# A change to a kernel

A Trainium2 kernel in raw Bass. Each change is traced through the code before it is run; then its result is given, and at the end why.

## The inputs

From the reference program:

~~~python
kernel_name = 'mk_audio_tower_d1_tok_audfeat768_r4_405c2b'
~~~

The reference program's inputs, by name, type and shape:

~~~text
x: float32 [4, 1024, 192]
L0_tok_w_dw: float32 [192, 1, 7]
L0_tok_b_dw: float32 [192]
L0_tok_w_pw: float32 [192, 192, 1]
L0_tok_b_pw: float32 [192]
L0_tok_gamma: float32 [192]
L0_tok_beta: float32 [192]
L0_attn_Wq: float32 [192, 192]
L0_attn_Wk: float32 [192, 192]
L0_attn_Wv: float32 [192, 192]
L0_attn_Wo: float32 [192, 192]
L0_ffn_Wg: float32 [192, 8]
L0_ffn_bg: float32 [8]
L0_ffn_W1: float32 [8, 192, 768]
L0_ffn_b1: float32 [8, 768]
L0_ffn_W2: float32 [8, 768, 192]
L0_ffn_b2: float32 [8, 192]
L0_ffn_Wv: float32 [192]
L0_ffn_bv: float32 []
L0_ffn_Wm: float32 [192]
L0_ffn_bm: float32 []
L0_ffn_Wo: float32 [2, 192]
L0_ffn_bo: float32 [192]
L0_ffn_bk_scale: float32 []
~~~

## The kernel

This version passes the check below. Parts that the changes do not touch are left out, as marked.

~~~python
from contextlib import ExitStack
import concourse.bass as bass
from concourse import mybir
P = 128
F32 = mybir.dt.float32
I32 = mybir.dt.int32
BF16 = mybir.dt.bfloat16
ALU = mybir.AluOpType
ACT = mybir.ActivationFunctionType
AX = mybir.AxisListType.X
B, S, D = 4, 1024, 192
DC = D // 2
DL = D - 128
TAPS = 7
HALO = TAPS // 2
N = S // 2
NT = N // P
TT = B * NT
NC = D // 2 + 1
NS = D // 2 - 1
NF = NT // 2
QT = N // 4
HEADS, HD = 12, 16
QUAD = 32
HG = HEADS // 4
HR = HD + 1
HC4 = 4 * HR
PARTS = 3
Q_PART = ((0,), (1,), (2,), (0, 1))
K_PART = ((0, 1), (0, 1), (0, 1), (2,))
FOUR = len(Q_PART)
STACK_LOADS = 2 * FOUR
PAIRS = HEADS // 2
def pair_units(j, g):
    return [(j, tuple(range(4 * g + 2 * i, 4 * g + 2 * i + 2))) for i in range(2)]
GROUPS = [pair_units(0, g) for g in range(HG)]
for g in range(HG):
    GROUPS += [[(j, tuple(range(4 * g, 4 * g + 4)))] for j in (3, 2)] + [pair_units(1, g)]
UNITS = [unit for group in GROUPS for unit in group]
NU = len(UNITS)
LAST_OF_HEADS = [max(n for n, (j, heads) in enumerate(UNITS) if heads[0] // 4 == g) for g in range(HG)]
E, HID = 8, 768
HC = HID // P
UPS = HC // 2
SLOT_TILES = TT + E - 1
EARLY = TT - NT
SURE = -(-(EARLY * P - E * (P - 1)) // P)
PASSES = (slice(0, EARLY), slice(EARLY, TT))
KEEP = int(N * (1.0 - 0.6))
LCH = 32
CH = N // LCH
GR = 4
SL = LCH // GR
LEVELS = CH.bit_length() - 1
GROUP_SCALE = 2.0 ** -7
EPS_LN = 1e-5
EPS_ATTN = 2e-12
V_MAX, CLAMP = 3.0, 10.0
MAGIC = float(0x5F3759DF)
RSQRT_ROUNDS = 3
class Steps:
    def __init__(self, eng, sem):
        self.eng, self.sem, self.count = eng, sem, 0
    def mark(self, ins):
        ins.then_inc(self.sem, 1)
        self.count += 1
        return ins
    def settle(self, but=0):
        self.eng.wait_ge(self.sem, self.count - but)
    def then(self, ins):
        self.mark(ins)
        self.settle()
def ahead(eng, sem, value):
    if not (isinstance(value, int) and value <= 0):
        eng.wait_ge(sem, value)
def build(nc, t):
    with ExitStack() as ctx:
        def sb(name, shape, dt=F32):
            return ctx.enter_context(nc.sbuf_tensor(name, shape, dt))
        def sem(name):
            return ctx.enter_context(nc.semaphore(name))
        ring = [ctx.enter_context(nc.psum_tensor(f"ring{i}", [P, 2, 512], F32)) for i in range(2)]
        att_all = ctx.enter_context(nc.psum_tensor("att", [P, HG, 512], F32))
        att = [att_all[:, i, :] for i in range(HG)]
        misc = ctx.enter_context(nc.psum_tensor("misc", [P, 512], F32))
        def squares(u):
            j, heads = UNITS[u]
            return (prob if len(heads) == 2 else prob4)[:, u % 4, :, 0:N - P * j]
        def turn_bank(b):
            return ring[b % 2] if b < B - 1 else att_all[:, 0:2, :]
        def slots_bank(i, slot):
            return ring[1][:, slot, :] if isinstance(i, int) and i < 2 else att[slot]
        ring4 = [r[:, :, :].rearrange("p a (b n) -> p (a b) n", b=2) for r in ring]
        wdw = sb("wdw", [P, 2, TAPS])
        vec2 = sb("vec2", [P, 2, 2])
        wpw = sb("wpw", [P, 2, D])
        dft_c = sb("dft_c", [P, 2, D])
        gamma = sb("gamma", [P, D])
        beta = sb("beta", [P, D])
# ... lines 100 to 129 left out
        def of_parity(ap, h):
            return ap.rearrange("p (n four) -> p n four", four=4)[:, :, 2 * h:2 * h + 2]
        def in_pairs(ap):
            return ap.rearrange("p (n two) -> p n two", two=2)
        def rows_of(h):
            return slice(DL * h, DL * h + DL)
        w1b_area = sb("w1b", [P, E * HID])
# ... lines 137 to 145 left out
        conv = wide[:, 0:S].rearrange("p (h n) -> p h n", h=2)
# ... lines 147 to 155 left out
        HALF = N // 2
        PACKED = N + HALF
        def long_tokens(ap, h):
            return ap[:, HALF * h:HALF * h + HALF]
        def short_tokens(ap, h):
            return ap[DL * h:DL * h + DL, N:PACKED]
# ... lines 162 to 164 left out
        def parts_in(area, first):
            return [area[:, first + i * HALF:first + (i + 1) * HALF].bitcast(BF16) for i in range(PARTS)]
        assert 2 * PARTS * HALF <= 2 * HID
        q_parts, k_parts, s_parts = parts_in(q_area, 0), parts_in(k_area, 0), parts_in(q_area, PARTS * HALF)
# ... lines 169 to 183 left out
        h_all = sb("h_all", [P, TT, D])
        x2_all = sb("x2_all", [P, TT, D])
        stats = sb("stats", [P, NT, 6])
        mv = sb("mv", [P, NT, 2])
        nx = sb("nx", [P, NT])
        ny = sb("ny", [P, NT])
# ... lines 190 to 264 left out
        def dram(name, shape, dt=F32):
            return nc.dram_tensor(name, shape, dt, kind="Internal").ap()
        part_dram = [dram(f"{n}_parts", (PARTS, HD, HEADS, N), BF16) for n in "qk"]
# ... lines 268 to 278 left out
        s_wa = sem("attention_weights_loaded")
# ... lines 280 to 292 left out
        q1_ready, q2_ready, q3_ready = sem("q_part1"), sem("q_part2"), sem("q_part3")
        k1_ready, k2_ready, k3_ready = sem("k_part1"), sem("k_part2"), sem("k_part3")
        q_rest, k_rest, s_rest = sem("q_rest"), sem("k_rest"), sem("short_rest")
        s1_ready, s2_ready, s3_ready = sem("short_part1"), sem("short_part2"), sem("short_part3")
        s_part_out = [sem("q_parts_stored"), sem("k_parts_stored")]
        s_stack = sem("stacks_loaded")
# ... lines 299 to 301 left out
        v_copied = sem("v_copied")
# ... lines 303 to 317 left out
        t2_done, t2_copied = sem("x2_transposed"), sem("x2T_copied")
        lg_done = sem("logits_done")
# ... lines 320 to 348 left out
        CONV = [(wdw, "w_dw"), (vec2, "vec2"), (ident, "ident")]
        FRONT = [(wpw, "w_pw"), (dft_c, "dft_c"), (cos_n, "cos_n"), (sin_n, "sin_n")]
        ATTN = [(gamma, "gamma"), (beta, "beta"), (wq, "wq"), (wk, "wk"), (wv, "wv"),
                (wo, "wo"), (pick, "pick"), (sel, "sel"), (pref, "pref"), (steps, "steps"), (ones, "ones")]
        MOE = [(tri_strict, "tri_strict"), (rev, "rev"), (thr, "thr"), (tidx, "tidx"), (wgm, "wgm"),
               (wvrow, "wvrow"), (bvcol, "bvcol"), (onecol, "onecol"), (scale3, "scale3"), (token_row, "token_row"),
               (lane_tab, "lane_tab"), (dump_tab, "dump_tab"),
               (b1t, "b1t")]
        TILE_PAIRS = (SLOT_TILES - 1) // 2
        LAST_PAIR = TILE_PAIRS - 1
        assert SLOT_TILES % 2 == 1
        IN_DRAM = SLOT_TILES - 2
        assert SURE == 5 and SURE % 2 == 1
        TAPS_EARLY = 5
        WARM_START, WARM_CONV, WARM_FOLD = 26, 26, 20
        WARM_PROJECT, WARM_EXPERTS, WARM_FEATURES, WARM_ROWS = 56, 32, 14, 10
        def order(front, project, attend):
            front(0)
            project(0)
            front(1)
            attend(0)
            project(1)
            for b in range(1, B):
                if b + 1 < B:
                    front(b + 1)
                attend(b)
                if b + 1 < B:
                    project(b + 1)
        def load_rows(eng, dst, dram_, parts):
            if len(parts) == 1:
                src = dram_[parts[0]].rearrange("d h n -> d (h n)")[:, None, :].to_broadcast([HD, 2, HEADS * N])
            else:
                src = dram_[0:2].rearrange("i d h n -> d i (h n)")
            eng.dma_start(dst.rearrange("p h n -> p (h n)"), src).then_inc(s_stack, 16)
        def store_parts(eng, b, h, parts, ready):
            if b > 0:
                eng.wait_ge(s_stack, 16 * STACK_LOADS * b)
            for i in range(PARTS):
                rows = part_dram[h][i].rearrange("d h n -> (d h) n")
                eng.wait_ge(ready[i], b + 1)
                eng.dma_start(rows[0:P, :], parts[i]).then_inc(s_part_out[h], 16)
                eng.wait_ge((s1_ready, s2_ready, s3_ready)[i], b + 1)
                eng.dma_start(rows[P:D, :], s_parts[i][rows_of(h), :]).then_inc(s_part_out[h], 16)
        def store_out(eng, odd):
            for i in range(2):
                for b in range(odd, B, 2):
                    eng.wait_ge(out_ready, B * i + b + 1)
                    first = NT * b + 2 * i
                    eng.dma_start(t["out"][P * first:P * first + 2 * P, :].rearrange("(n p) d -> p n d", p=P),
                                  h_all[:, first:first + 2, :]).then_inc(s_out, 16)
        @block.sync
        def _(sp):
            def load(dst, name, s):
                sp.dma_start(dst if isinstance(dst, bass.AP) else dst[:], t[name]).then_inc(s, 16)
            def load_x(b):
                if b > 0:
                    sp.wait_ge(tap_sums_done, min(b, 2))
                    sp.wait_ge(conv_done, 2 * b)
                sp.dma_start(xin[:, 0, HALO:HALO + S], t["x"][b, 0:P, :]).then_inc(s_x, 16)
                for h in range(2):
                    first = HALO - 2 * h
                    sp.dma_start(xin[rows_of(h), 1, first:first + S], t["x"][b, P:D, :]).then_inc(s_x, 16)
            load_x(0)
            for dst, name in FRONT:
                load(dst, name, s_wf)
            for dst, name in ATTN:
                load(dst, name, s_wa)
            load_x(1)
            def front(b):
                if 0 < b < B - 1:
                    sp.wait_ge(s_stack, 16 * STACK_LOADS * b)
                    load_x(b + 1)
            def project(b):
                store_parts(sp, b, 0, q_parts, (q1_ready, q2_ready, q3_ready))
                sp.wait_ge(s_part_out[0], 16 * 2 * PARTS * (b + 1))
                if b > 0:
                    sp.wait_ge(s_done, NU * b)
                for j, parts in enumerate(Q_PART):
                    load_rows(sp, q_stack[j::FOUR, :, :], part_dram[0], parts)
            def save_x2(b):
                sp.wait_ge(x2_ready, b + 1)
                rows = x2_dram[N * b:N * b + N, :].rearrange("(n p) d -> p n d", p=P)
                tiles = slice(NT * b, NT * b + NT)
                sp.dma_start(rows[:, :, 0:D], x2_all[:, tiles, :]).then_inc(s_saved, 16)
                sp.dma_start(rows[:, :, D:2 * P], x2_all[:, tiles, P:D]).then_inc(s_saved, 16)
            def attend(b):
                if b > 0:
                    save_x2(b - 1)
# ... lines 437 to 444 left out
            sp.wait_ge(conv_done, 2 * B)
            sp.wait_ge(s_stack, 16 * STACK_LOADS * B)
            sp.dma_start(w2[:], t["w2"]).then_inc(s_w2, 16)
            sp.wait_ge(s_done, NU * B)
# ... lines 449 to 483 left out
        def _(pool):
            minus_one = pool.to_reg(-1.0)
            nc.gpsimd.memset(idle[:], 0.0).then_inc(idle_zeroed, 1)
            nc.gpsimd.memset(xin[:, :, 0:HALO - 2], 0.0).then_inc(pool_step, 1)
            nc.gpsimd.memset(xin[:, 0, HALO - 2:HALO], 0.0).then_inc(pool_step, 1)
            nc.gpsimd.memset(xin[:, :, HALO + S:], 0.0).then_inc(zeroed, 1)
            nc.gpsimd.memset(va[:], 0.0).then_inc(pool_step, 1)
            pool.wait_ge(pool_step, 3)
            nc.gpsimd.memset(va[:, :, :, HD:HD + 1], 1.0).then_inc(zeroed, 1)
            def front(b):
                pass
            def project(b):
                store_parts(pool, b, 1, k_parts, (k1_ready, k2_ready, k3_ready))
            def attend(b):
                if b == B - 1:
                    pool.wait_ge(v_done, B)
                    nc.gpsimd.memset(xnT[DC:DC + 1, 1, :], 1.0).then_inc(ones_rows, 1)
                    pool.wait_ge(q3_ready, B)
                    pool.wait_ge(k3_ready, B)
                    pool.wait_ge(k2_ready, B)
                    nc.gpsimd.memset(x2T[DC:DC + 1, 1, :], 1.0).then_inc(ones_rows, 1)
                for n in range(NU):
                    pool.wait_ge(sq_done, NU * b + n + 1)
                    diag = squares(n)[:, :, 0:P]
                    nc.gpsimd.affine_select(diag, diag, [[0, len(UNITS[n][1])], [1, P]], ALU.is_ge, minus_one,
                                            base=0, channel_multiplier=-1).then_inc(p_ready, 1)
            order(front, project, attend)
            def gather(i, slot):
                if i == 0:
                    pool.wait_ge(s_saved, 32 * (B - 1))
                    pool.wait_ge(slots_named, 1)
                    pool.wait_ge(back_done, 2 * B)
                if i == SURE:
                    pool.wait_ge(s_saved, 32 * B)
                    pool.wait_ge(slots_named, 2)
                ahead(pool, xst_done, i - 1)
                known = x2_dram[0:N * (B - 1 if i < SURE else B), :]
                nc.gpsimd.indirect_dma_start(xs[slot], None, known,
                                             bass.IndirectOffsetOnAxis(source_i[:, i:i + 1], 0)).then_inc(s_xs[slot], 16)
            def store_slots(i, slot):
                if i == IN_DRAM:
                    pool.wait_ge(s_lane, 16)
                if i == SURE:
                    pool.wait_ge(slots_named, 2)
                pool.wait_ge(vc_ready, i + 1)
                nc.gpsimd.indirect_dma_start(ffn_dram, bass.IndirectOffsetOnAxis(target_i[:, i:i + 1], 0),
                                             ys[slot], None).then_inc(s_ys[slot], 16)
            for i in range(SURE):
                gather(i, i % 2)
            pool.wait_ge(s_vzero, 16)
            for i in range(SLOT_TILES):
                store_slots(i, i % 2)
# ... lines 536 to 538 left out
        def _(act):
            def front(b):
                act.wait_ge(col_done, 2 * b + 1)
                if b > 0:
                    act.wait_ge(row_done, b)
                else:
                    act.wait_ge(gh_zeroed, 1)
                nc.scalar.activation(gh[0:1, 0, D:D + NC], ring[1][0:1, 1, 0:NC], ACT.Copy).then_inc(gh_copied, 1)
                act.wait_ge(col_done, 2 * b + 2)
                nc.scalar.activation(gh[:, :, 0:D], ring[0][:, :, 0:D], ACT.Copy).then_inc(gh_copied, 1)
                if b > 0:
                    prefixes(b - 1)
                act.wait_ge(row_done, b + 1)
                if b > 0:
                    act.wait_ge(xn_ready, b)
                    act.wait_ge(xt_done, 2 * b)
                nc.scalar.activation(y[:, 0:2, 0:NC], ring4[1][:, 0:2, NS:D], ACT.Copy).then_inc(a_copied, 1)
                nc.scalar.activation(xn[:, 0:2, 0:NS], ring4[1][:, 0:2, 0:NS], ACT.Copy).then_inc(a_copied, 1)
            def attend(b):
                if b == B - 1:
                    for done in range(B - 1):
                        turned(done)
                if b == 0:
                    act.wait_ge(s_wa, 16 * len(ATTN))
                for n in range(NU):
                    j, heads = UNITS[n]
                    act.wait_ge(s_done, NU * b + n + 1)
                    if n == 0 and b > 0:
                        act.wait_ge(wo_done, b)
                    if n >= 4 or b > 0:
                        act.wait_ge(av_done, NU * b + n - 3)
                    bank = (ring if len(heads) == 2 else ring4)[n % 2]
                    nc.scalar.activation(squares(n), bank[:, :, 0:N - P * j], ACT.Square,
                                         bias=ones[:, 0:1], scale=0.25).then_inc(sq_done, 1)
                    if b == B - 1 and n == 3:
                        exponents(0)
            def sums(b):
                for g in range(HG):
                    act.wait_ge(av_done, NU * b + LAST_OF_HEADS[g] + 1)
                    if g == 0 and b > 0:
                        act.wait_ge(tok_done, 2 * b)
                    nc.scalar.activation(oT[:, g, :], att[g], ACT.Copy).then_inc(ot_copied, 1)
            def turned_back(b):
                act.wait_ge(back_done, 2 * b + 2)
                nc.scalar.activation(att_T, ring_packed[0], ACT.Copy).then_inc(back_copied, 1)
            def project(b):
                if b == 0:
                    copy_taps(1)
                if b > 0:
                    act.wait_ge(v_done, b)
                for c in range(2):
                    act.wait_ge(xt_done, 2 * b + c + 1)
                    nc.scalar.activation((xn_long, xn_short)[c], ring[0][:, c, :], ACT.Copy).then_inc(xt_copied, 1)
                if b > 0:
                    sums(b - 1)
                for source, total, into, ready, freed in (
                        (q_done, q_sum, q_parts, q1_ready, s_part_out[0]), (q_done, k_sum, k_parts, k1_ready, s_part_out[1]),
                        (k_done, s_sum, s_parts, s1_ready, s_part_out[1])):
                    act.wait_ge(source, b + 1)
                    if b > 0:
                        act.wait_ge(freed, 16 * 2 * PARTS * b)
                    nc.scalar.activation(into[0], total, ACT.Copy).then_inc(ready, 1)
                for left, into, left_ready, ready in ((q_left, q_parts, q_rest, q2_ready), (k_left, k_parts, k_rest, k2_ready),
                                                      (s_left, s_parts, s_rest, s2_ready)):
                    act.wait_ge(left_ready, b + 1)
                    nc.scalar.activation(into[1], left, ACT.Copy).then_inc(ready, 1)
                act.wait_ge(v_done, b + 1)
                if b == 0:
                    act.wait_ge(zeroed, 2)
                else:
                    act.wait_ge(av_done, NU * b)
                nc.scalar.activation(va[:, :, :, 0:HD],
                                     ring4[1][:, :, 0:D].rearrange("p t (h d) -> p t h d", d=HD),
                                     ACT.Copy).then_inc(v_copied, 1)
                if b > 0:
                    turned_back(b - 1)
                    act.wait_ge(s_done, NU * b)
                act.wait_ge(s_part_out[1], 16 * 2 * PARTS * (b + 1))
                for j, parts in enumerate(K_PART):
                    load_rows(act, k_stack[j::FOUR, :, :], part_dram[1], parts)
                if b == B - 1:
                    prefixes(b)
            def prefixes(b):
                act.wait_ge(pre_done, b + 1)
                nc.scalar.activation(pref[0:NT, :], misc[0:NT, 2 * P:2 * P + HG * HC4], ACT.Copy
                                     ).then_inc(pre_copied, 1)
# ... lines 625 to 629 left out
            def copy_taps(n):
                act.wait_ge(tap_sums_done, n + 1)
                nc.scalar.activation(conv_s, att[n], ACT.Identity, bias=vec2[:, 0, 1:2]).then_inc(tap_sums_copied, 1)
            copy_taps(0)
            def exponents(n):
                act.wait_ge(nd_ready, n + 1)
                nc.scalar.activation(ex[:, PASSES[n], :], ex[:, PASSES[n], :], ACT.Exp).then_inc(ex_ready, 1)
            def turned(b):
                act.wait_ge(t2_done, b + 1)
                if b == 0:
                    act.wait_ge(k3_ready, B)
                if b >= 2:
                    act.wait_ge(lg_done, b - 1)
                nc.scalar.activation((xnT, x2T)[b % 2][0:DC, :, :], turn_bank(b)[0:DC, :, :],
                                     ACT.Copy).then_inc(t2_copied, 1)
# ... lines 645 to 648 left out
            def copy_slots(i, slot):
                act.wait_ge(xst_done, i + 1)
                ahead(act, up_done, i - 1)
                nc.scalar.activation(xsT[slot][:], slots_bank(i, slot)[:, 0:2 * P].rearrange("p (c n) -> p c n", c=2),
                                     ACT.Copy).then_inc(xst_copied, 1)
            def gelu(i, slot):
                act.wait_ge(w1_fetched, 3 * i + 3)
                act.wait_ge(up_done, i + 1)
                ahead(act, dn_done, i - 1)
                for c in range(HC):
                    nc.scalar.activation(hT[slot][:, c, :], ring[slot][:, c % 2, P * (c // 2):P * (c // 2) + P],
                                         ACT.Gelu_apprx_tanh, bias=b1_col[slot][:, c:c + 1]
                                         ).then_inc(gelu_done, 1)
            def pair(i, last=False):
                gelu(2 * i + 1, 1)
                copy_slots(2 * i + 2, 0)
                gelu(2 * i + 2, 0)
                if not last:
                    copy_slots(2 * i + 3, 1)
# ... lines 668 to 682 left out
        def _(dve):
            st = Steps(dve, dve_step)
            def convolve(b, halves=(0, 1), some=range(TAPS)):
                dve.wait_ge(s_x, 48 * (b + 1))
                if b == 0:
                    dve.wait_ge(s_wc, 16 * len(CONV))
                if b > 0:
                    dve.wait_ge(pw_done, 2 * b)
# ... lines 691 to 699 left out
                        if tap == 0:
                            ins = nc.vector.tensor_scalar(dst, src, w, vec2[:, 0, c:c + 1], ALU.mult, ALU.add)
                        else:
                            st.settle(but=len(chains) - 1)
                            ins = nc.vector.scalar_tensor_tensor(dst, src, w, dst, ALU.mult, ALU.add)
                        st.mark(ins)
                if TAPS - 1 in some:
                    st.settle()
                    nc.vector.tensor_scalar(nz[:, 0:1], nz[:, 0:1], 1.0, None, ALU.mult).then_inc(conv_done, len(halves))
            def layernorm(src, dst):
                for i in range(NT):
                    st.mark(nc.vector.bn_stats(stats[:, i, :], src(i)))
                st.settle()
                for i in range(NT):
                    st.mark(nc.vector.bn_aggr(mv[:, i, :], stats[:, i, :]))
                st.settle()
                st.then(nc.vector.tensor_scalar(nx[:], mv[:, :, 1], EPS_LN, None, ALU.add))
                st.then(nc.vector.tensor_scalar(ny[:].bitcast(I32), nx[:].bitcast(I32), -0.5, MAGIC,
                                                ALU.mult, ALU.add))
                for _ in range(RSQRT_ROUNDS):
                    st.then(nc.vector.tensor_tensor(nz[:], ny[:], ny[:], ALU.mult))
                    st.then(nc.vector.scalar_tensor_tensor(nz[:], nz[:], -0.5, nx[:], ALU.mult, ALU.mult))
                    st.then(nc.vector.scalar_tensor_tensor(ny[:], nz[:], 1.5, ny[:], ALU.add, ALU.mult))
                for i in range(NT):
                    st.mark(nc.vector.tensor_scalar(dst(i), src(i), mv[:, i, 0:1], ny[:, i:i + 1],
                                                    ALU.subtract, ALU.mult))
                st.settle()
            def pool(b):
                V = nc.vector
                even_n = N // 2
                def gather(into, bank, c):
                    st.then(V.tensor_reduce(into, bank, AX, ALU.max))
                    st.then(V.tensor_scalar(into, into, vec2[:, 1, c:c + 1], 0.0, ALU.add, ALU.max))
                def fold(of, low, high, h):
                    near, far = of[:, 0:P], of[:, even_n - h:even_n - h - P:-1]
                    V.tensor_tensor(low, near, far, ALU.add).then_inc(pool_done, 1)
                    V.tensor_tensor(high[:, 1 - h:], near[:, 1 - h:], far[:, 1 - h:], ALU.subtract).then_inc(pool_done, 1)
                dve.wait_ge(pw_done, 2 * b + 1)
                if b > 0:
# ... lines 739 to 746 left out
            def untangle(b):
                dve.wait_ge(row_done, b + 1)
                if b > 0:
                    dve.wait_ge(xt_done, 2 * b)
                st.mark(nc.vector.tensor_copy(y[:, 2:4, 0:NC], ring4[1][:, 2:4, NS:D]))
                nc.vector.tensor_copy(xn[:, 2:4, 0:NS], ring4[1][:, 2:4, 0:NS]).then_inc(y_done, 1)
                st.settle()
                dve.wait_ge(y_done, b + 1)
                dve.wait_ge(a_copied, 2 * (b + 1))
                sine = xn[:, :, 0:NS]
                st.then(nc.vector.tensor_tensor(y[:, :, D - 1:NC - 1:-1], y[:, :, 1:NC - 1], sine, ALU.add))
                st.then(nc.vector.tensor_tensor(y[:, :, 1:NC - 1], y[:, :, 1:NC - 1], sine, ALU.subtract))
            def normalise(b):
                layernorm(lambda i: y[:, i, :], lambda i: y[:, i, :])
                if b == 0:
                    dve.wait_ge(s_wa, 16 * len(ATTN))
                else:
                    dve.wait_ge(xt_done, 2 * b)
                hb = h_all[:, NT * b:NT * b + NT, :]
                g3 = gamma[:, None, :].to_broadcast([P, NT, D])
                b3 = beta[:, None, :].to_broadcast([P, NT, D])
                st.then(nc.vector.tensor_tensor(hb, y[:], g3, ALU.mult))
                st.then(nc.vector.tensor_tensor(hb, hb, b3, ALU.add))
                layernorm(lambda i: h_all[:, NT * b + i, :], lambda i: xn[:, i, :])
                nc.vector.tensor_copy(nz[:, 0:1], xn[:, 0, 0:1]).then_inc(xn_ready, 1)
            def front(b):
                pool(b)
                if b == 0:
                    convolve(1, (0,))
                if b >= 2:
                    add_attended(b - 2)
                    normalise_again(b - 2)
                untangle(b)
                normalise(b)
                if b == 0:
                    convolve(1, (1,))
                elif b < B - 1:
                    convolve(b + 1, (0,))
            def project(b):
                if 0 < b < B - 1:
                    convolve(b + 1, (1,), range(TAPS_EARLY))
                for total, into, left, ready, left_ready in ((q_sum, q_parts, q_left, q1_ready, q_rest),
                                                             (k_sum, k_parts, k_left, k1_ready, k_rest),
                                                             (s_sum, s_parts, s_left, s1_ready, s_rest)):
                    if left_ready is s_rest and b > 0:
                        dve.wait_ge(av_done, NU * b)
                    dve.wait_ge(ready, b + 1)
                    nc.vector.tensor_tensor(left, total, into[0], ALU.subtract).then_inc(left_ready, 1)
                for into, left, ready, left_ready, last_ready in ((q_parts, q_left, q2_ready, q_rest, q3_ready),
                                                                  (k_parts, k_left, k2_ready, k_rest, k3_ready),
                                                                  (s_parts, s_left, s2_ready, s_rest, s3_ready)):
                    dve.wait_ge(left_ready, b + 1)
                    dve.wait_ge(ready, b + 1)
                    nc.vector.tensor_tensor(into[2], left, into[1], ALU.subtract).then_inc(last_ready, 1)
                dve.wait_ge(s3_ready, b + 1)
                if b > 0:
                    divide(b - 1)
                    if b < B - 1:
                        convolve(b + 1, (1,), range(TAPS_EARLY, TAPS))
                if b == B - 1:
                    add_attended(b - 1)
                    normalise_again(b - 1)
            def attend(b):
                if b == B - 1:
                    choose(0)
                    place(0)
                    name_tiles(0)
                    name_slots(0)
            def normalise_again(b):
                layernorm(lambda i: h_all[:, NT * b + i, :], lambda i: x2_all[:, NT * b + i, 0:D])
                nc.vector.tensor_copy(nz[:, 0:1], x2_all[:, NT * b, 0:1]).then_inc(x2_ready, 1)
            def divide(b):
                for a in range(2):
                    dve.wait_ge(tok_done, 2 * b + a + 1)
                    st.then(nc.vector.reciprocal(rden[:, a, :], by_token[:, a, :, HD]))
                    nc.vector.tensor_tensor(attended[:, a, :, :], by_token[:, a, :, 0:HD],
                                            rden[:, a, :, None].to_broadcast([P, 2 * HEADS, HD]), ALU.mult
                                            ).then_inc(o_ready, 1)
            def add_attended(b):
                dve.wait_ge(wo_done, b + 1)
                hb = h_all[:, NT * b:NT * b + NT, :].rearrange("p (a i) d -> p a i d", a=2)
                st.then(nc.vector.tensor_tensor(hb, hb, projected, ALU.add))
                nc.vector.tensor_copy(nz[:, 0:1], h_all[:, NT * b, 0:1]).then_inc(attn_added, 1)
            V = nc.vector
# ... lines 831 to 974 left out
            def fetch_w1(i, slot, bias=True):
                e = dve.value_load(te_i[0:1, bass.ds(i, 1)], min_val=0, max_val=E - 1)
                ahead(dve, up_done, i - 1)
                V.tensor_copy(w1_wide[slot], w1a[:, bass.ds(e * HID, HID)]).then_inc(w1_fetched, 1)
                V.tensor_copy(w1_pair[slot], w1b[:, bass.ds(e * (HID // 2), HID // 2)]).then_inc(w1_fetched, 1)
                if bias:
                    fetch_bias(i, slot, e)
            def fetch_bias(i, slot, e):
                ahead(dve, gelu_done, HC * (i - 1))
                V.tensor_copy(b1_col[slot], b1t[:, bass.ds(e * HC, HC)]).then_inc(w1_fetched, 1)
            def count_higher(i):
                b = i // NT
                if i > 1:
                    st.settle(but=1)
                st.mark(V.tensor_scalar((junk, junk2)[i % 2], wide[:, N * b:N * b + N], score[:, i:i + 1], None,
                                        ALU.is_gt, ALU.add, accum_out=pos[:, i:i + 1]))
# ... lines 991 to 1087 left out
            def times(dst, later, earlier):
                st.then(V.tensor_tensor(gp[:], later[:, :, None, :].to_broadcast([P, 4, 4, 4]),
                                        earlier.rearrange("p k j -> p j k")[:, None, :, :]
                                        .to_broadcast([P, 4, 4, 4]), ALU.mult))
                return V.tensor_reduce(dst, gp[:], AX, ALU.add)
# ... lines 1093 to 1174 left out
        def _(pe):
            def keep_clock(n, bank=att[2]):
                for _ in range(n):
                    nc.tensor.matmul(bank[:, 0:2 * P], idle[:, 0:P], idle[:], start=True, stop=True)
            def pointwise(b):
                if b > 0:
                    pe.wait_ge(gh_copied, 2 * b)
                    pe.wait_ge(y_done, b)
                    pe.wait_ge(a_copied, 2 * b)
                    pe.wait_ge(v_copied, b)
                for h in range(2):
                    pe.wait_ge(conv_done, 2 * b + 1 + h)
                    nc.tensor.matmul(ring[1][rows_of(h), 0, :], wpw[:, 0, P:D], conv[:, h, :], start=True, stop=False)
                if b > 0:
                    pe.wait_ge(s_rest, b)
                    ahead(pe, back_copied, b - 1)
                for h in range(2):
                    nc.tensor.matmul(ring[0][:, h, :], wpw[:, 0, 0:P], conv[:, h, :], start=True, stop=False)
                if b < 2:
                    pe.wait_ge(tap_sums_copied, b + 1)
                for h in range(2):
                    last = nc.tensor.matmul(ring[0][:, h, :], wpw[rows_of(h), 1, 0:P], conv_s[rows_of(h), :],
                                            start=False, stop=True)
                last.then_inc(pw_done, 1)
                for h in range(2):
                    last = nc.tensor.matmul(ring[1][rows_of(h), 0, :], wpw[rows_of(h), 1, P:D], conv_s[rows_of(h), :],
                                            start=False, stop=True)
                last.then_inc(pw_done, 1)
            def transform(b):
                middle = ring[1][:, 1, 0:NC]
                parts = ((even, even_s, slice(0, NC)), (odd, odd_s, slice(NC, D)))
                pe.wait_ge(pool_done, 8 * b + 4)
                for i in range(NF):
                    for src, _, dst in parts:
# ... lines 1209 to 1231 left out
                last.then_inc(row_done, 1)
            def turn_channels(src, wait, done):
                for i in range(NT):
                    wait(i)
                    h, k = divmod(i, 2)
                    last = nc.tensor.transpose(long_tokens(ring_packed[0], h)[:, P * k:P * k + P], src[:, i, 0:P], ident[:])
                last.then_inc(done, 1)
                for k in range(2):
                    for h in range(2):
                        last = nc.tensor.matmul(short_tokens(ring_packed[0], h)[:, P * k:P * k + P],
                                                src[:, 2 * h + k, P:D], ident[:], start=True, stop=True)
                last.then_inc(done, 1)
            def by_tokens(out, src, w):
                for i in range(NT):
                    h, k = divmod(i, 2)
                    nc.tensor.matmul(out[i], long_tokens(src, h)[:, P * k:P * k + P], w[:, 0, :], start=(k == 0), stop=False)
                for k in range(2):
                    for h in range(2):
                        last = nc.tensor.matmul(out[2 * h + k], short_tokens(src, h)[:, P * k:P * k + P],
                                                w[DL * h:DL * h + DL, 1, :], start=False, stop=(k == 1))
                return last
            def project(b):
                pe.wait_ge(xn_ready, b + 1)
                if b > 0:
                    pe.wait_ge(sq_done, NU * b)
                for c in range(2):
                    for i in range(NT):
                        if c == 0:
                            last = nc.tensor.transpose(ring[0][:, 0, P * i:P * i + P], xn[:, i, 0:P], ident[:])
                        else:
                            for h in range(2):
                                last = nc.tensor.matmul(ring[0][rows_of(h), 1, P * i:P * i + P], xn[:, i, P:D], ident[:],
                                                        start=True, stop=True)
                    last.then_inc(xt_done, 1)
                if b == 0:
                    keep_clock(10, misc)
                pe.wait_ge(xt_copied, 2 * b + 1)
                nc.tensor.matmul(q_sum, wq[:, 0, 0:P], xn_long, start=True, stop=False)
                pe.wait_ge(xt_copied, 2 * b + 2)
                nc.tensor.matmul(k_sum, wk[:, 0, 0:P], xn_long, start=True, stop=False)
                for h, w in enumerate((wq, wk)):
                    nc.tensor.matmul(s_sum[rows_of(h), :], w[:, 0, P:D], xn_long, start=True, stop=False)
                for h, (total, w) in enumerate(((q_sum, wq), (k_sum, wk))):
                    last = nc.tensor.matmul(total, w[rows_of(h), 1, 0:P], xn_short[rows_of(h), :], start=False, stop=True)
                last.then_inc(q_done, 1)
                for h, w in enumerate((wq, wk)):
                    last = nc.tensor.matmul(s_sum[rows_of(h), :], w[rows_of(h), 1, P:D], xn_short[rows_of(h), :],
                                            start=False, stop=True)
                last.then_inc(k_done, 1)
                if b > 0:
                    turn_attended(b - 1)
                pe.wait_ge(q_rest, b + 1)
                for i in range(NT):
                    nc.tensor.matmul(ring4[1][:, i, 0:D], xn_long[:, P * i:P * i + P], wv[:, 0, :], start=(i % 2 == 0), stop=False)
                for k in range(2):
                    for h in range(2):
                        i = 2 * h + k
                        last = nc.tensor.matmul(ring4[1][:, i, 0:D], xn_short[rows_of(h), P * i:P * i + P],
                                                wv[rows_of(h), 1, :], start=False, stop=(k == 1))
                last.then_inc(v_done, 1)
                if b > 0:
                    pe.wait_ge(s_rest, b + 1)
                    turn_back(b - 1)
                else:
                    keep_clock(8, misc)
                if b == B - 1:
                    prefixes(b)
                    output(b - 1)
            def prefixes(b):
                pe.wait_ge(v_copied, b + 1)
                for j in range(NT):
                    last = nc.tensor.matmul(misc[0:NT, 2 * P:2 * P + HG * HC4], steps[:, j, :],
                                            va[:, j, :, 0:HR], start=(j == 0), stop=(j == NT - 1))
                last.then_inc(pre_done, 1)
# ... lines 1306 to 1317 left out
            def turn_back(b):
                turn_channels(att_tok, lambda i: pe.wait_ge(o_ready, 2 * b + i // 2 + 1), back_done)
            def output(b):
                pe.wait_ge(back_copied, b + 1)
                by_tokens([projected[:, i // 2, i % 2, :] for i in range(NT)], att_T, wo).then_inc(wo_done, 1)
            def attend(b):
                pe.wait_ge(s_stack, 16 * STACK_LOADS * (b + 1))
                def scores(n):
                    j, heads = UNITS[n]
                    bank = (ring if len(heads) == 2 else ring4)[n % 2]
                    if n == 1 and b < B - 1:
                        pe.wait_ge(y_done, b + 2)
                        pe.wait_ge(a_copied, 2 * (b + 2))
                    if n >= 2:
                        pe.wait_ge(sq_done, NU * b + n - 1)
                    for at, h in enumerate(heads):
                        last = nc.tensor.matmul(bank[:, at, 0:N - P * j],
                                                k_stack[:, h, P * j:P * j + P], q_stack[:, h, P * j:N],
                                                start=True, stop=True)
                    last.then_inc(s_done, 1)
                def values(n):
                    j, heads = UNITS[n]
                    if n == 0 and b > 0:
                        pe.wait_ge(attn_added, b)
                    pe.wait_ge(p_ready, NU * b + n + 1)
                    for at, h in enumerate(heads):
                        g, q = divmod(h, 4)
                        last = nc.tensor.matmul(att[g][QUAD * q:QUAD * q + QUAD, P * j:N],
                                                va[:, j, h, :], squares(n)[:, at, :],
                                                start=(j == 0), stop=(j == 1))
                    last.then_inc(av_done, 1)
                first = [sum(len(group) for group in GROUPS[:i]) for i in range(len(GROUPS) + 1)]
                for n in range(NU + 2):
                    if n < NU:
                        scores(n)
                    if b == B - 1 and n == 0:
                        count(0)
                    for i in range(len(GROUPS)):
                        if first[i + 1] - 1 == n - 2:
                            for u in range(first[i], first[i + 1]):
                                values(u)
            def turn(b):
                pe.wait_ge(x2_ready, b + 1)
                if b >= 2:
                    pe.wait_ge(t2_copied, b - 1)
                for c in range(2):
                    for i in range(NT):
                        last = nc.tensor.transpose(turn_bank(b)[0:DC, c, P * i:P * i + P],
                                                   x2_all[:, NT * b + i, DC * c:DC * c + DC], ident[:])
                last.then_inc(t2_done, 1)
            def count(n):
                pe.wait_ge(oh_ready, n + 1)
                chosen = oh[:, PASSES[n], :].rearrange("p t e -> p (t e)")
                w = chosen.shape[1]
                nc.tensor.matmul(misc[:, 2 * P:2 * P + w], tri_strict[:], chosen, start=True, stop=True)
                nc.tensor.matmul(misc[:, 3 * P:3 * P + w], ones[:], chosen, start=True, stop=True).then_inc(cnt_done, 1)
            def find_tokens(n):
                pe.wait_ge(pos_ready, n + 1)
                for i in range(PASSES[n].start, PASSES[n].stop):
                    last = nc.tensor.matmul(misc[:, 2 * P:2 * P + 2 * SLOT_TILES], lane_hot[:, i, :],
                                            by_slot[:, i, :, :].rearrange("p k i -> p (k i)"),
                                            start=(i == PASSES[n].start), stop=(i == PASSES[n].stop - 1))
                last.then_inc(slots_found, 1)
            def logits(b):
                for i in range(NT):
                    at = 16 * (NT * b + i)
                    for c in range(2):
                        last = nc.tensor.matmul(misc[:, at:at + E + 1],
                                                (xnT, x2T)[b % 2][0:DC + c, c, P * i:P * i + P],
                                                wgm[0:DC + c, c, :], start=(c == 0), stop=(c == 1))
                last.then_inc(lg_done, 1)
            def sum_taps(b):
                for tap in range(TAPS):
                    last = nc.tensor.matmul(att[b], taps[:, tap, :], of_parity(xin[:, 1, tap:tap + S], 0),
                                            start=(tap == 0), stop=(tap == TAPS - 1))
                last.then_inc(tap_sums_done, 1)
# ... lines 1394 to 1400 left out
            keep_clock(WARM_CONV)
            pe.wait_ge(s_wf, 16 * len(FRONT))
            pointwise(0)
            keep_clock(WARM_FOLD)
# ... lines 1405 to 1408 left out
            keep_clock(WARM_PROJECT)
            pe.wait_ge(s_wa, 16 * len(ATTN))
            project(0)
            pointwise(1)
# ... lines 1413 to 1416 left out
            for b in range(1, B):
                if b + 1 < B:
                    pointwise(b + 1)
                    output(b - 1)
                    transform(b + 1)
                if b + 1 == B:
                    pe.wait_ge(s_wm, 16 * len(MOE))
                    pe.wait_ge(ones_rows, 2)
                    turn(0)
                    turn(1)
                    for done in range(b):
                        if done == b - 1:
                            turn(done)
                        pe.wait_ge(t2_copied, done + 1)
                        logits(done)
                attend(b)
                if b + 1 < B:
                    project(b + 1)
            pe.wait_ge(sq_done, NU * B)
            find_tokens(0)
            turn_attended(B - 1)
            keep_clock(6, ring[1][:, 0, :])
            turn_back(B - 1)
            keep_clock(6, ring[1][:, 0, :])
            output(B - 1)
            keep_clock(8, ring[0][:, 1, :])
            def turn_slots(i, slot, loads):
                pe.wait_ge(s_xs[slot], 16 * loads)
                ahead(pe, xst_copied, i - 1)
                bank = slots_bank(i, slot)
                nc.tensor.transpose(bank[:, 0:P], xs[slot][:, 0:P], ident[:])
                nc.tensor.transpose(bank[:, P:2 * P], xs[slot][:, P:2 * P], ident[:]).then_inc(xst_done, 1)
# ... lines 1449 to 1461 left out
            def down(i, slot):
                e = pe.value_load(te_i[0:1, bass.ds(i, 1)], min_val=0, max_val=E - 1)
                ahead(pe, ys_copied, i)
                for c in range(HC):
                    if c % 2 == 0:
                        pe.wait_ge(gelu_done, HC * i + c + 2)
                    last = nc.tensor.matmul(att[2][:, 0:D], hT[slot][:, c, :],
                                            w2[:, bass.ds((e * HC + c) * D, D)],
                                            start=(c == 0), stop=(c == HC - 1))
                last.then_inc(dn_done, 1)
            def expert_pair(i, last=False):
                up(2 * i + 1, 1)
                turn_slots(2 * i + 2, 0, i + 2)
                down(2 * i, 0)
                up(2 * i + 2, 0)
                if not last:
                    turn_slots(2 * i + 3, 1, i + 2)
                down(2 * i + 1, 1)
# ... lines 1480 to 1550 left out
    def chunked(w):
        return np.ascontiguousarray(w.reshape(2, DC, -1).transpose(1, 0, 2))
    o = {}
    def long_short(w):
        return np.ascontiguousarray(np.stack([w[:P], np.concatenate([w[P:], w[P:]])], 1))
# ... lines 1556 to 1561 left out
    def by_dim(w):
        return w.T.reshape(D, HEADS, HD).transpose(0, 2, 1).reshape(D, D)
# ... lines 1564 to 1626 left out
def kernel(**inputs):
# ... lines 1628 to 1632 left out
    for name, a in layouts(inputs, np).items():
        arrays[f"in_{name}"] = a
        t[name] = nc.dram_tensor(f"in_{name}", a.shape, mybir.dt.from_np(a.dtype), kind="ExternalInput").ap()
    t["out"] = nc.dram_tensor("out_0", (B * N, D), F32, kind="ExternalOutput").ap()
# ... lines 1637 to 1640 left out
~~~

## The check

Each version is built for the chip and then run in the instruction-level simulator with its race detector on. The run must end, and the outputs must be finite and agree with the reference within bounds. A version can fail by a data race, a semaphore race, a deadlock, NaN or inf, wrong values, a read of memory that it has not written, or a refusal by the build. The simulator fills memory that was never written with NaN and refuses most reads of bytes that still belong to an earlier tile. The race detector takes semaphore waits and drains, with what follows from them, as order. Queue order serves between TensorE's matmuls and transposes, except in the row-tile case below; on another engine it does not order a compute instruction's write after an earlier compute instruction's read, whatever the distance. It also counts as data races, when nothing orders them, two engines on one PSUM bank and 32-partition quadrant, reads included; two matmuls from different row tiles of one tiling mode into one bank and quadrant; and two Pool instructions in which different Q7 cores both read or both write the same 16 partitions, the cores being counted from each operand's start partition. A wait on an engine's compute instruction covers its earlier compute instructions. Most reads of SBUF or PSUM bytes last written under another tensor's name are refused, padding included.

## Change 1, to the kernel above

~~~diff
--- before.py
+++ after.py
@@ -87,7 +87,7 @@
             j, heads = UNITS[u]
             return (prob if len(heads) == 2 else prob4)[:, u % 4, :, 0:N - P * j]
         def turn_bank(b):
-            return ring[b % 2] if b < B - 1 else att_all[:, 0:2, :]
+            return ring[b % 2] if b < 2 else att_all[:, 0:2, :]
         def slots_bank(i, slot):
             return ring[1][:, slot, :] if isinstance(i, int) and i < 2 else att[slot]
         ring4 = [r[:, :, :].rearrange("p a (b n) -> p (a b) n", b=2) for r in ring]
@@ -360,6 +360,7 @@
         IN_DRAM = SLOT_TILES - 2
         assert SURE == 5 and SURE % 2 == 1
         TAPS_EARLY = 5
+        LOGITS_AT, COUNT_AT = 1, 5
         WARM_START, WARM_CONV, WARM_FOLD = 26, 26, 20
         WARM_PROJECT, WARM_EXPERTS, WARM_FEATURES, WARM_ROWS = 56, 32, 14, 10
         def order(front, project, attend):
@@ -380,15 +381,6 @@
             else:
                 src = dram_[0:2].rearrange("i d h n -> d i (h n)")
             eng.dma_start(dst.rearrange("p h n -> p (h n)"), src).then_inc(s_stack, 16)
-        def store_parts(eng, b, h, parts, ready):
-            if b > 0:
-                eng.wait_ge(s_stack, 16 * STACK_LOADS * b)
-            for i in range(PARTS):
-                rows = part_dram[h][i].rearrange("d h n -> (d h) n")
-                eng.wait_ge(ready[i], b + 1)
-                eng.dma_start(rows[0:P, :], parts[i]).then_inc(s_part_out[h], 16)
-                eng.wait_ge((s1_ready, s2_ready, s3_ready)[i], b + 1)
-                eng.dma_start(rows[P:D, :], s_parts[i][rows_of(h), :]).then_inc(s_part_out[h], 16)
         def store_out(eng, odd):
             for i in range(2):
                 for b in range(odd, B, 2):
@@ -419,7 +411,17 @@
                     sp.wait_ge(s_stack, 16 * STACK_LOADS * b)
                     load_x(b + 1)
             def project(b):
-                store_parts(sp, b, 0, q_parts, (q1_ready, q2_ready, q3_ready))
+                if b > 0:
+                    sp.wait_ge(s_stack, 16 * STACK_LOADS * b)
+                for i in range(PARTS):
+                    rows = [d[i].rearrange("d h n -> (d h) n") for d in part_dram]
+                    sp.wait_ge((q1_ready, q2_ready, q3_ready)[i], b + 1)
+                    sp.dma_start(rows[0][0:P, :], q_parts[i]).then_inc(s_part_out[0], 16)
+                    sp.wait_ge((k1_ready, k2_ready, k3_ready)[i], b + 1)
+                    sp.dma_start(rows[1][0:P, :], k_parts[i]).then_inc(s_part_out[1], 16)
+                    sp.wait_ge((s1_ready, s2_ready, s3_ready)[i], b + 1)
+                    for h in range(2):
+                        sp.dma_start(rows[h][P:D, :], s_parts[i][rows_of(h), :]).then_inc(s_part_out[h], 16)
                 sp.wait_ge(s_part_out[0], 16 * 2 * PARTS * (b + 1))
                 if b > 0:
                     sp.wait_ge(s_done, NU * b)
@@ -493,7 +495,7 @@
             def front(b):
                 pass
             def project(b):
-                store_parts(pool, b, 1, k_parts, (k1_ready, k2_ready, k3_ready))
+                pass
             def attend(b):
                 if b == B - 1:
                     pool.wait_ge(v_done, B)
@@ -570,7 +572,7 @@
                     bank = (ring if len(heads) == 2 else ring4)[n % 2]
                     nc.scalar.activation(squares(n), bank[:, :, 0:N - P * j], ACT.Square,
                                          bias=ones[:, 0:1], scale=0.25).then_inc(sq_done, 1)
-                    if b == B - 1 and n == 3:
+                    if b == B - 1 and n == COUNT_AT + 1:
                         exponents(0)
             def sums(b):
                 for g in range(HG):
@@ -706,7 +708,7 @@
                 if TAPS - 1 in some:
                     st.settle()
                     nc.vector.tensor_scalar(nz[:, 0:1], nz[:, 0:1], 1.0, None, ALU.mult).then_inc(conv_done, len(halves))
-            def layernorm(src, dst):
+            def layernorm(src, dst, affine=None):
                 for i in range(NT):
                     st.mark(nc.vector.bn_stats(stats[:, i, :], src(i)))
                 st.settle()
@@ -720,6 +722,9 @@
                     st.then(nc.vector.tensor_tensor(nz[:], ny[:], ny[:], ALU.mult))
                     st.then(nc.vector.scalar_tensor_tensor(nz[:], nz[:], -0.5, nx[:], ALU.mult, ALU.mult))
                     st.then(nc.vector.scalar_tensor_tensor(ny[:], nz[:], 1.5, ny[:], ALU.add, ALU.mult))
+                if affine is not None:
+                    affine()
+                    return
                 for i in range(NT):
                     st.mark(nc.vector.tensor_scalar(dst(i), src(i), mv[:, i, 0:1], ny[:, i:i + 1],
                                                     ALU.subtract, ALU.mult))
@@ -757,16 +762,20 @@
                 st.then(nc.vector.tensor_tensor(y[:, :, D - 1:NC - 1:-1], y[:, :, 1:NC - 1], sine, ALU.add))
                 st.then(nc.vector.tensor_tensor(y[:, :, 1:NC - 1], y[:, :, 1:NC - 1], sine, ALU.subtract))
             def normalise(b):
-                layernorm(lambda i: y[:, i, :], lambda i: y[:, i, :])
-                if b == 0:
-                    dve.wait_ge(s_wa, 16 * len(ATTN))
-                else:
+                def affine():
+                    if b == 0:
+                        dve.wait_ge(s_wa, 16 * len(ATTN))
+                    for i in range(NT):
+                        st.mark(nc.vector.scalar_tensor_tensor(y[:, i, :], y[:, i, :], mv[:, i, 0:1], gamma[:],
+                                                               ALU.subtract, ALU.mult))
+                    st.settle()
+                    for i in range(NT):
+                        st.mark(nc.vector.scalar_tensor_tensor(h_all[:, NT * b + i, :], y[:, i, :], ny[:, i:i + 1], beta[:],
+                                                               ALU.mult, ALU.add))
+                    st.settle()
+                layernorm(lambda i: y[:, i, :], None, affine)
+                if b > 0:
                     dve.wait_ge(xt_done, 2 * b)
-                hb = h_all[:, NT * b:NT * b + NT, :]
-                g3 = gamma[:, None, :].to_broadcast([P, NT, D])
-                b3 = beta[:, None, :].to_broadcast([P, NT, D])
-                st.then(nc.vector.tensor_tensor(hb, y[:], g3, ALU.mult))
-                st.then(nc.vector.tensor_tensor(hb, hb, b3, ALU.add))
                 layernorm(lambda i: h_all[:, NT * b + i, :], lambda i: xn[:, i, :])
                 nc.vector.tensor_copy(nz[:, 0:1], xn[:, 0, 0:1]).then_inc(xn_ready, 1)
             def front(b):
@@ -1182,9 +1191,13 @@
                     pe.wait_ge(y_done, b)
                     pe.wait_ge(a_copied, 2 * b)
                     pe.wait_ge(v_copied, b)
+                def short_outputs():
+                    for h in range(2):
+                        nc.tensor.matmul(ring[1][rows_of(h), 0, :], wpw[:, 0, P:D], conv[:, h, :], start=True, stop=False)
                 for h in range(2):
                     pe.wait_ge(conv_done, 2 * b + 1 + h)
-                    nc.tensor.matmul(ring[1][rows_of(h), 0, :], wpw[:, 0, P:D], conv[:, h, :], start=True, stop=False)
+                if b >= 2:
+                    short_outputs()
                 if b > 0:
                     pe.wait_ge(s_rest, b)
                     ahead(pe, back_copied, b - 1)
@@ -1196,6 +1209,10 @@
                     last = nc.tensor.matmul(ring[0][:, h, :], wpw[rows_of(h), 1, 0:P], conv_s[rows_of(h), :],
                                             start=False, stop=True)
                 last.then_inc(pw_done, 1)
+                if b < 2:
+                    if b > 0:
+                        pe.wait_ge(v_copied, b)
+                    short_outputs()
                 for h in range(2):
                     last = nc.tensor.matmul(ring[1][rows_of(h), 0, :], wpw[rows_of(h), 1, P:D], conv_s[rows_of(h), :],
                                             start=False, stop=True)
@@ -1350,7 +1367,10 @@
                 for n in range(NU + 2):
                     if n < NU:
                         scores(n)
-                    if b == B - 1 and n == 0:
+                    if b == B - 1 and n == LOGITS_AT:
+                        pe.wait_ge(t2_copied, B - 1)
+                        logits(B - 2)
+                    if b == B - 1 and n == COUNT_AT:
                         count(0)
                     for i in range(len(GROUPS)):
                         if first[i + 1] - 1 == n - 2:
@@ -1424,11 +1444,10 @@
                     pe.wait_ge(ones_rows, 2)
                     turn(0)
                     turn(1)
-                    for done in range(b):
-                        if done == b - 1:
-                            turn(done)
+                    for done in range(b - 1):
                         pe.wait_ge(t2_copied, done + 1)
                         logits(done)
+                    turn(b - 1)
                 attend(b)
                 if b + 1 < B:
                     project(b + 1)
~~~

### Trace

1. Hunks in order.
- `turn_bank`: batch 2 moves from `ring[0]` to `att_all[:, 0:2, :]`.
- New integers `LOGITS_AT, COUNT_AT = 1, 5`.
- `store_parts` goes away. SP's `project` now stores q, k and short parts, and Pool's `project` is empty (`s_part_out`, `part_dram`, `s_stack`).
- ACT: `exponents(0)` moves from n = 3 to n = 6.
- DVE: `layernorm` gains `affine`, and `normalise` uses it (`y`, `mv`, `ny`, `gamma`, `beta`, `h_all`, `xt_done`).
- PE `pointwise`: the short outputs into `ring[1]` slot 0 are issued later for b < 2.
- PE `attend`: `logits(2)` moves to n = 1 and `count(0)` to n = 5. The main loop keeps `logits(0)`, `logits(1)` and `turn(2)`.

2. Are att banks 0 and 1 free when `turn(2)` writes them? It waits `x2_ready` 3. DVE raises this in `normalise_again(2)`, after `divide(2)` and `add_attended(2)` on the same engine. The latter waits `wo_done` 3, and `output(2)` waits `back_copied` 3, which ACT raises in `turned_back(2)`, after its `sums(2)` reads of `att`. Both reading engines are therefore behind the wait, wherever `projected` and `by_token` lie. `pe.wait_ge(x2_ready, b + 1)` closes it.

3. Can PE overwrite att[0] while ACT's `turned(2)` still reads it? GROUPS begin with three pairs of units, so `first` = 0, 2, 4, 6. Group 0 runs its values when 1 == n − 2, so at n = 3. PE has by then passed `pe.wait_ge(t2_copied, B - 1)`, value 3, at n = 1. ACT copies 0, 1 and 2 in order, so 3 means batch 2 is copied. Values then starts a fresh group with `start=(j == 0)`, which clears the bits the transposes set. Ordered.

4. Are the ring banks safe now that the wait for copy 3 comes after `scores(0)` and `scores(1)`? The first writes `ring[0]`, read by `turned(0)`; `logits(0)` waited `t2_copied` 1. The second writes `ring[1]`, read by `turned(1)`; `logits(1)` waited 2. `turned(2)` no longer reads a ring bank, so these two waits are enough.

5. Does the n = 1 wait deadlock? ACT enters `attend(3)` with the three `turned` calls before any `s_done` wait. `turned(2)` needs `t2_done` 3, issued by PE before `attend`, and `lg_done` 1 from `logits(0)`, also earlier. It writes `xnT` only after `logits(0)` has read it. `turn(2)` needs `t2_copied` 1 and `x2_ready` 3, from DVE's `project(3)`. No cycle.

6. `misc` bank: `logits(2)` writes columns 128 to 184. ACT's `prefixes(3)` read of `misc` precedes its `turned` calls, so `t2_copied` covers it. The DVE reads of the logits lie in `choose`, which is left out. `logits(2)` was already the third `lg_done` increment, and it stays so. Between n = 1 and n = 5 PE writes only ring and att, so DVE reads of the logits meet no PE write in `misc`; `count(0)` waits `oh_ready` 1.

7. Could `count(0)` at n = 5 and `exponents(0)` after unit 6 block each other? Square 6 needs `s_done` for unit 6, from PE's n = 6, after `count(0)`. So `oh_ready` must not need `ex_ready`. In the kernel above, `count(0)` stood at n = 0 and `exponents(0)` after unit 3, whose scores also came after the count, so that same dependency would already have stopped it. Units 0 to 5 run first: square 4 needs `av_done` 1 (values at n = 3), and square 6 needs `av_done` 3 (values at n = 5, after the count). These values need only Pool and ACT. DVE holds no duty towards these units except `oh_ready`. It closes.

8. SP stores. Each batch gives `s_part_out[0]` three q stores and three short stores, so 96; `[1]` also gets 96. The waits `16 * 2 * PARTS * (b + 1)` = 96, 192, 288, 384 are full totals. Overwriting `part_dram` follows `s_stack` 128·b, which counts both the q and k loads. ACT's rewriting of `s_parts` follows waits on both `s_part_out` semaphores: the q and k part copies come first in that loop. The dtypes are bf16 on both sides, as a plain HWDGE store needs.

9. Can SP be late in a cycle? Before `project(2)` it waits `conv_done` 6 (end of DVE `project(1)`) and `x2_ready` 1 (DVE `front(2)`). Before `project(3)` it waits `x2_ready` 2 (DVE `front(3)`). All precede the DVE work that makes the parts. Parts 1 and 2 come from ACT before its `s_part_out[1]` wait, and part 3 from DVE. SP's `s_done` wait follows all the k stores. No cycle.

10. Pool loses its waits on k and s parts and on `s_stack`. Its next accesses are the ones-row memsets: `xnT` after `v_done` 4, and `x2T` after `q3_ready`, `k3_ready` and `k2_ready` 4, stated there explicitly. The definitions of `xnT` and `x2T` are left out, so whether `xnT` shares other bytes cannot be read. `affine_select` follows `sq_done`, and the gathers follow `back_done` 8. No printed access rested on the removed waits alone.

11. `normalise`: the first pass gives (y − mean)·gamma in place, settled; the second gives y·ny + beta into `h_all`, settled. Algebra agrees with the old order. Pointer scalars are fp32 `[P, 1]`, and both tensors are `[P, D]` from partition 0, so no quadrant mismatch. For b = 0 `s_wa` is awaited before `gamma` is read. The `xt_done` wait moved later, yet it still precedes the `xn` writes of the second `layernorm`; `untangle` also waited for it. ACT's next write to `y` waits `xn_ready`.

12. `pointwise`: for b < 2, `ring[0]` finishes and raises the first `pw_done`, then the short outputs start `ring[1]` slot 0 and the accumulating row tiles follow. `v_copied` 1 is awaited for b = 1, both `conv_done` values are awaited first, and each half h has its own quadrants. `conv` is read before the second `pw_done`, and `convolve` waits `pw_done` 2b, so it may not overwrite early. DVE reading `ring[0]` after the first `pw_done` meets PE in other banks only. The full-array matmul followed by a row tile on the same quadrants already occurs on `ring[0]`; the Trainium skill says PSUM writes from matmuls land in issue order, and its collision concerns different row tiles of one mode.

13. Weighing: no fault appears in the printed lines. The riskiest new access is ACT's read of att[0] and att[1] for batch 2 against the values of the last attention; `pe.wait_ge(t2_copied, B - 1)` at n = 1, two trips before the first values, closes it. The remaining risk lies in the left-out `choose` and buffer views. The forecast is a pass.

Verdict before the run: it passes the check (chance of passing: 86 in 100).

### Result

The version passed the check. It also gave the right result on a Trainium2 chip.

## Why change 1 passed

A near version failed with a data race:

~~~text
PsumBankConflict: PSUM bank conflict (core 0): Activation READ(ring0) and the earlier PE WRITE(ring0) both use PSUM bank 0, partitions 0-31, and nothing orders them: the earlier instruction is PE instruction #885 and engine Activation is only synchronized with PE instructions through #884.
Prior Instruction I-4840 :  PE Matmult wait:S[stacks_loaded]>=512 out=[dt.float32@ring0_set:[[1024, 128], [1, 512]]] in=[dt.bfloat16@w1b_set:[[12288, 128], [1, 512]], dt.bfloat16@w1b_set+6144:[[12288, 128], [1, 128]]] start_tensor_calc=True stop_tensor_calc=True tile_size=(128, 128) tile_position=(0, 0) 
[cut]
~~~

From that version to this one:

~~~diff
--- before.py
+++ after.py
@@ -88,5 +88,5 @@
             return (prob if len(heads) == 2 else prob4)[:, u % 4, :, 0:N - P * j]
         def turn_bank(b):
-            return ring[b % 2] if b < B - 1 else att_all[:, 0:2, :]
+            return ring[b % 2] if b < 2 else att_all[:, 0:2, :]
         def slots_bank(i, slot):
             return ring[1][:, slot, :] if isinstance(i, int) and i < 2 else att[slot]
~~~

The place that could most easily have broken is the hand-over from `turn(2)` to the last attention. PE transposes batch 2 with `turn(b - 1)` and goes straight into `attend(3)`. Its first work, `scores(0)`, writes `ring[0]`. The wait for the copy, `pe.wait_ge(t2_copied, B - 1)`, comes only at n = 1.

`return ring[b % 2] if b < 2 else att_all[:, 0:2, :]` keeps this right: batch 2 lies in att banks 0 and 1. Bank 0 is next written by values at n = 3 and bank 1 at n = 5, both after that wait. `scores(0)` and `scores(1)` overwrite only the transposes of batches 0 and 1, whose copies the waits before `logits(0)` and `logits(1)` already cover.

The near version had `b < B - 1`, so batch 2 used `ring[0]`. Its message shows a PE write of `ring0` after `stacks_loaded]>=512`, which is 16 · 8 · 4, the wait that opens `attend(3)`. ACT's read of `ring0`, likely `turned(2)`, is ordered only through PE #884, likely the last transpose, and not with #885, the first score matmul.

The rule is that two engines on one PSUM bank and quadrant need an order between them. The check states it, and the Trainium skill's PSUM page gives it as a hardware error.

The trace in hindsight. The forecast was right. Step 4 decided it: "`turned(2)` no longer reads a ring bank", so the waits for copies 1 and 2 suffice for `scores(0)` and `scores(1)`. Step 3 closed the new home: group 0 is units 0 and 1, so its values run at n = 3, after the wait at n = 1.

The recounts hold: 96 per batch on each `s_part_out`, `misc` columns 128 to 184, `conv_done` 6, values of units 2 and 3 at n = 5. Step 7 is wrong that these values need only Pool and ACT: `values(0)` also waits `attn_added` 3 from DVE. DVE raises it before the `x2_ready` 3 that `turn(2)` awaited, so the step's conclusion stands. 

Steps 6, 7 and 10 leaned on left-out lines (`choose`, the definitions of `xnT` and `x2T`). The pass settles those doubts for the simulator, and the chip run gave the right result.

To carry over. When a wait for a PSUM copy is moved later into a loop, list every bank that the matmuls issued before it write, and check that the pending copy reads none of them.
